# A change to a kernel

A Trainium2 kernel in Tile for eight cores. Each change is traced through the code before it is run; then its result is given, and at the end why.

## The inputs

From the reference program:

~~~python
kernel_name = 'mk_conv_preact_d4_conv_nchw16_r2_52a106'
~~~

The reference program's inputs, by name, type and shape, before any split over the cores:

~~~text
x: bfloat16 [8, 16, 64, 64]
L0_conv_W: bfloat16 [4, 4, 48, 48, 3, 3]
L0_conv_b: bfloat16 [4, 4, 48]
L1_conv_weight: bfloat16 [16, 16, 3, 3]
L2_conv_base_weight: bfloat16 [16, 16, 9, 9]
L2_conv_spline_weight: bfloat16 [16, 16, 9, 9, 8]
L2_conv_spline_scaler: bfloat16 [16, 16, 9, 9]
L2_conv_bias_weight: bfloat16 [16]
L3_conv_combinator: bfloat16 [16, 144]
L3_conv_bias: bfloat16 [16]
~~~

## The kernel

This version passes the check below. Parts that the changes do not touch are left out, as marked.

~~~python
import ml_dtypes
import numpy as np
import concourse.bass as bass
import concourse.tile as tile
from concourse import mybir
from concourse.kernels.custom_comms.mesh import tile_mesh_allgather_device
AF = mybir.ActivationFunctionType
ALU = mybir.AluOpType
F32 = mybir.dt.float32
BF = mybir.dt.bfloat16
F16 = mybir.dt.float16
PSUM = bass.MemoryType.PSUM
RIGHT, UP, DOWN = 0, 1, 2
GROUPS = {
    (0, 0): (DOWN, RIGHT), (0, 1): (DOWN, UP, RIGHT), (0, 2): (DOWN, UP, RIGHT), (0, 3): (UP, RIGHT),
    (1, 0): (DOWN, RIGHT), (1, 1): (DOWN, UP, RIGHT), (1, 2): (DOWN, UP, RIGHT), (1, 3): (UP, RIGHT),
    (2, 0): (DOWN, RIGHT), (2, 1): (DOWN, UP, RIGHT), (2, 2): (DOWN, UP, RIGHT), (2, 3): (UP, RIGHT),
    (3, 0): (DOWN,), (3, 1): (DOWN,), (3, 2): (DOWN,), (3, 3): (RIGHT,),
}
BASE = 12
RAWW = 168
NP = 27
SW = 68
# ... lines 24 to 27 left out
def parity_q(c, r):
    return (c + r + 1) % 2 == 1
def nmask(deltas, force0=()):
    m = np.zeros((128, 4), np.float32)
    for q, d in enumerate(deltas):
        for n in (-1, 0, 1, 2):
            for ys in range(2):
                ok = d is not None and 0 <= n + d + ys <= 2 and (q, n) not in force0
# ... lines 36 to 42 left out
def kernel(tc, ins, outs):
# ... lines 44 to 52 left out
    for p in range(128):
        for G in range(2):
            s = 4 * G + p // 32
            fconst[p, 256 + G] = 5.5 - (s + 2)
            fconst[p, 258 + G] = bspl6(5.5 - (s + 2))
# ... lines 58 to 66 left out
    for p in range(128):
        bc[p, 448 + p // 16 % 2 * 64 + p % 16 * 4 + p // 32] = 1.0
    bc[0, 256:272] = 1.0
    bc[1, 272:288] = 1.0
    bc[0, 288:352] = -1e30
    bc[1, 352:416] = -1e30
    with (
# ... lines 74 to 79 stand in the diff
        xs = sp.tile([128, 512], BF, name="xs")
        xE = sp.tile([128, 8, 64], BF, name="xE")
# ... lines 82 to 127 stand in the diff
        edgeTop = cb[:, 288:352]
# ... lines 129 to 173 stand in the diff
                    nc.vector.transpose(z[0:k, 2 - n, kx, 0:p1 - p0],
                                        bass.AP(a.tensor, a.offset, [a.ap[0], [RAWW, p1 - p0], [3, 2], [9, 16]]))
                dst = T[0:k, :, rd, 2 * p0:2 * p1, 16 * yo:16 * yo + 16]
                src = z[0:k, 2 - n, :, 0:p1 - p0].rearrange("p k a (b c) -> p k (a b) c", b=2)
                mask = cf[0:k, moff + 2 - n:moff + 3 - n]
                if act:
# ... lines 180 to 221 stand in the diff
            nc.tensor.matmul(bps[:], brep[:].rearrange("p a b -> p (a b)"), ident[0:48, 0:48], start=True, stop=True)
            bias = sp.tile([128, 48], F32, name="bias")
            nc.vector.tensor_copy(bias[:], bps[:])
            bcell = sp.tile([128, 48], F32, name="bcell")
# ... lines 226 to 268 stand in the diff
                bank = pp.tile([128, 512], F32, name="bank")
                steps = [(rd, kx) for rd in range(1 if packed(c, r) else 2) for kx in range(3)]
                if outq:
                    nc.tensor.matmul(bank[0:32, 0:64], edgeE[0:k], edgeTop[0:k], start=True, stop=False, skip_group_check=True)
                for st, (rd, kx) in enumerate(steps):
                    for q in range(4):
                        i = read_idx(c, r, rd) + 8 * q
                        nc.tensor.matmul(bank[32 * q:32 * q + 32, :], wblock(c, r, g, rd, kx), X[0:k, i:i + 8, 1 + kx:65 + kx],
                                         start=(st == 0 and not (outq and q == 0)), stop=(st == len(steps) - 1), skip_group_check=True)
                if (c, r) == (3, 3):
                    fin[0] = bank
                    return
                s = stg.tile([128, 8, 64], BF, name="stage", bufs=10)
# ... lines 282 to 288 stand in the diff
                bank = px.tile([128, 64], F32, name="xbank")
                steps = [(rd, kx) for rd in range(1 if packed(c, r) else 2) for kx in range(3)]
                for g in gs:
                    q = (DOWN, UP, RIGHT).index(g)
                    nc.tensor.matmul(bank[32 * q:32 * q + 32], edgeE[0:k], edgeBot[0:k], start=True, stop=False, skip_group_check=True)
                for st, (rd, kx) in enumerate(steps):
                    for g in gs:
                        q = (DOWN, UP, RIGHT).index(g)
                        i = read_idx(c, r, rd) + 32
                        nc.tensor.matmul(bank[32 * q:32 * q + 32], wblock(c, r, g, rd, kx), X[0:k, i:i + 1, 1 + kx:65 + kx],
                                         start=False, stop=(st == len(steps) - 1), skip_group_check=True)
                s = stg.tile([128, 1, 64], BF, name="xstage", bufs=6)
                qs = [(DOWN, UP, RIGHT).index(g) for g in gs]
                if len(gs) == 3:
                    nc.scalar.activation(s[0:96, 0], bank[0:96], AF.Relu, bias=bcell[0:96, c * 4 + r:c * 4 + r + 1])
                else:
# ... lines 305 to 427 stand in the diff
            return s
        h1, h2, h3 = padded("h1"), padded("h2"), padded("h3")
        def econv(dst, H, bd, of, first, last):
            mm = nc.tensor.matmul
            n = 0
            for kx in range(3):
                mm(dst[:], bd[:, 1, kx], H[:, :, kx:kx + 64], start=first and n == 0, stop=False, skip_group_check=True)
                n += 1
            for kx in range(3):
                mm(dst[:, 64:512], bd[:, 0, kx], H[:, 0:7, kx:kx + 64], start=False, stop=False, skip_group_check=True)
# ... lines 438 to 443 stand in the diff
            tc.tile_pool(name="pe", bufs=1, space=PSUM) as pe,
            tc.tile_pool(name="pq2", bufs=1, space=PSUM) as pq,
        ):
            def gn_coeffs(st, name, mat):
                gp = pq.tile([128, 2], F32, name="gp" + name, tag="small")
                nc.tensor.matmul(gp[:], mat, st[:], start=True, stop=True)
                mv = sp.tile([128, 2], F32, name="mv" + name)
                nc.vector.tensor_copy(mv[:], gp[:])
                var = sp.tile([128, 1], F32, name="var" + name)
                nc.vector.tensor_tensor(var[:], mv[:, 0:1], mv[:, 0:1], op=ALU.mult)
# ... lines 454 to 472 stand in the diff
            nc.scalar.activation(junk2[:], x2[:], AF.Square, accum_out=st2[:, 1:2])
            x2h = sp.tile([128, 512], BF, name="x2h")
            x2l = sp.tile([128, 512], BF, name="x2l")
            nc.vector.tensor_copy(x2h[:], x2[:])
            nc.vector.tensor_tensor(x2l[:], x2[:], x2h[:], op=ALU.subtract)
            XR = [pe.tile([128, 512], F32, name=f"XR{h}") for h in range(4)]
            for src, s in ((x2h, True), (x2l, False)):
                for h in range(4):
                    p = slice(32 * h, 32 * h + 32)
# ... lines 482 to 488 stand in the diff
            for G in range(2):
                nc.vector.scalar_tensor_tensor(bG[:, G:G + 1], nb2[:], 2.5, cf[:, 256 + G:257 + G], op0=ALU.mult, op1=ALU.add)
            nc.scalar.activation(h2[:, :, 1:65], v3(x2[:]), AF.Silu, scale=rstd2[:], bias=nb2[:])
            for h in range(4):
                for G in range(2):
                    v = wp.tile([128, 512], F16, name="v")
                    nc.scalar.activation(v[:], XR[h][:], AF.Abs, scale=scl[:], bias=bG[:, G:G + 1])
                    w = wp.tile([128, 512], F16, name="w")
                    u = wp.tile([128, 512], F16, name="u")
                    nc.vector.tensor_scalar(w[:], v[:], 2.0, 2.0, op0=ALU.min, op1=ALU.subtract)
                    nc.vector.tensor_scalar(u[:], v[:], 1.0, 1.0, op0=ALU.min, op1=ALU.subtract)
                    w2 = wp.tile([128, 512], F16, name="w2")
                    u2 = wp.tile([128, 512], F16, name="u2")
                    nc.scalar.activation(w2[:], w[:], AF.Square)
                    nc.scalar.activation(u2[:], u[:], AF.Square, scale=2.0)
                    w3 = wp.tile([128, 512], F16, name="w3")
                    u3 = wp.tile([128, 512], F16, name="u3")
                    nc.vector.tensor_tensor(w3[:], w2[:], w[:], op=ALU.mult)
# ... lines 507 to 525 stand in the diff
            nc.vector.tensor_copy(x3h[:], x3[:])
            nc.gpsimd.tensor_tensor(x3l[:], x3[:], x3h[:], op=ALU.subtract)
            acc3 = pe.tile([128, 512], F32, name="acc3", tag="acc")
            nc.tensor.matmul(acc3[:], perm, x3h[:], start=True, stop=False, skip_group_check=True)
            nc.tensor.matmul(acc3[:], perm, x3l[:], start=False, stop=False, skip_group_check=True)
            econv(acc3, h3, bd3, of3, False, True)
            y = sp.tile([64, 8, 2, 64], BF, name="y")
            nc.scalar.activation(y[:, :, 0], v3(acc3[0:64]), AF.Identity, bias=b3[0:64])
            nc.vector.tensor_scalar(y[:, :, 1], v3(acc3[64:128]), b3[64:128], None, op0=ALU.add)
        every = sp.tile([64, 8, 1024], BF, name="every")
        tile_mesh_allgather_device(tc, every[:], y[:].rearrange("p a b c -> p (a b c)"), "R p f -> S p R f", replica_groups=[list(range(8))])
        nc.sync.dma_start(out=out.rearrange("n c (h y) w -> (c h) n (y w)", h=4), in_=every[:])
~~~

## The check

Each version is built for the chip and then run in the instruction-level simulator with its race detector on. The run must end, and the outputs must be finite and agree with the reference within bounds. A version can fail by a data race, a semaphore race, a deadlock, NaN or inf, wrong values, a read of memory that it has not written, or a refusal by the build. The simulator fills memory that was never written with NaN and refuses most reads of bytes that still belong to an earlier tile. Tile gives a tile its slot at its first write; tiles of one tag take their slots in the order in which the code first writes them, while other ready work may be reordered; a deadlock over slots is found when the kernel is built.

## Change 1, to the kernel above

~~~diff
--- before.py
+++ after.py
@@ -74,6 +74,7 @@
         tc.tile_pool(name="s", bufs=1) as sp,
         tc.tile_pool(name="w", bufs=2) as wp,
         tc.tile_pool(name="stg", bufs=4) as stg,
+        tc.manual_schedule(),
     ):
         cb = sp.tile([128, 576], BF, name="cb")
         cf = sp.tile([128, 280], F32, name="cf")
@@ -82,46 +83,71 @@
         xQ = sp.tile([64, 32, 64], BF, name="xQ")
         bsrc = sp.tile([50, 16], BF, name="bsrc")
         raw = sp.tile([128, NP, RAWW], BF, name="raw")
+        raw1 = sp.tile([128, RAWW], BF, name="raw1")
+        raw1f = sp.tile([128, RAWW], BF, name="raw1f")
+        raw3 = sp.tile([128, 48 * 6], BF, name="raw3")
+        swt = sp.tile([128, 2, 9, 9, 8], BF, name="swt")
+        sct = sp.tile([128, 2, 9, 9], BF, name="sct")
+        bwt = sp.tile([128, 2, 9, 9], BF, name="bwt")
+        raw2 = sp.tile([128, 3, RAWW], BF, name="raw2")
+        warm = sp.tile([128, 1], F32, name="warm")
+        expo = sp.tile([128, 1], F32, name="expo")
         x_in = ins["x"]
+        xr = x_in[0].rearrange("c (t y) w -> y c t w", y=2)
+        Wrow = ins["L0_conv_W"].rearrange("c r (h o) i a b -> (c r h o) (i a b)", h=1)
+        def rep8(ap):
+            return bass.AP(ap.tensor, ap.offset, [[0, 8]] + [list(a) for a in ap.ap])
+        def wload(q, j, delta, p0, p1):
+            d0 = BASE - 3 * delta
+            nc.sync.dma_start(out=raw[32 * q:32 * q + 32, p0:p1, d0:d0 + 144],
+                              in_=Wrow[32 * p0:32 * p1, j * 144:j * 144 + 144].rearrange("(p k) f -> k p f", k=32))
         nc.vector.memset(raw[0:64, 0:6, 0:16], 0.0)
         nc.vector.memset(raw[0:64, 0:6, 150:RAWW], 0.0)
         nc.vector.memset(xQ[:, 0:32:31], 0.0)
-        warm = sp.tile([128, 1], F32, name="warm")
-        expo = sp.tile([128, 1], F32, name="expo")
         nc.vector.memset(expo[:], -0.5)
-        Wrow = ins["L0_conv_W"].rearrange("c r (h o) i a b -> (c r h o) (i a b)", h=1)
-        def wload(eng, q, j, delta, p0, p1):
-            d0 = BASE - 3 * delta
-            eng.dma_start(out=raw[32 * q:32 * q + 32, p0:p1, d0:d0 + 144],
-                          in_=Wrow[32 * p0:32 * p1, j * 144:j * 144 + 144].rearrange("(p k) f -> k p f", k=32))
-        xr = x_in[0].rearrange("c (t y) w -> y c t w", y=2)
+        nc.gpsimd.memset(raw[:, 6:NP, 0:16], 0.0)
+        nc.gpsimd.memset(raw[:, 6:NP, 150:RAWW], 0.0)
+        nc.gpsimd.memset(raw3[:], 0.0)
+        nc.gpsimd.memset(raw1f[:], 0.0)
+        nc.gpsimd.memset(raw2[:], 0.0)
         nc.sync.dma_start(out=xs[:], in_=x_in[0].rearrange("c (a y) w -> (c a) (y w)", a=8))
         nc.scalar.dma_start(out=xQ[16:32, 0:32], in_=xr[0])
         nc.scalar.dma_start(out=xQ[32:48, 0:32], in_=xr[1])
         nc.scalar.dma_start(out=cb[:], in_=const(bc, "cbf", bfn)[:])
         nc.scalar.activation(warm[:], expo[:], AF.Silu)
         nc.sync.dma_start(out=cf[:], in_=const(fconst, "cff")[:])
-        wload(nc.sync, 0, 0, 0, 0, 6)
-        wload(nc.sync, 1, 0, 2, 0, 6)
+        wload(0, 0, 0, 0, 6)
+        wload(1, 0, 2, 0, 6)
         nc.sync.dma_start(out=bsrc[0:48], in_=ins["L0_conv_b"].rearrange("c r (g o) -> (c r g) o", g=3))
         nc.sync.dma_start(out=xQ[0:16, 1:32], in_=xr[1, :, 0:31])
         nc.sync.dma_start(out=xQ[48:64, 0:31], in_=xr[0, :, 1:32])
-        nc.sync.dma_start(out=bsrc[48:49], in_=ins["L2_conv_bias_weight"].rearrange("(a o) -> a o", a=1))
-        nc.sync.dma_start(out=bsrc[49:50], in_=ins["L3_conv_bias"].rearrange("(a o) -> a o", a=1))
-        nc.gpsimd.memset(raw[:, 6:NP, 0:16], 0.0)
-        nc.gpsimd.memset(raw[:, 6:NP, 150:RAWW], 0.0)
         for c in range(1, 4):
             p0, p1 = 6 * c, 6 * c + 6
-            wload(nc.sync, 0, 0, 0, p0, p1)
-            wload(nc.sync, 1, 1, -1, p0, p1)
-            wload(nc.sync, 2, 2, 0, p0, p1)
-            wload(nc.sync, 3, 1, 1, p0, p1)
+            wload(0, 0, 0, p0, p1)
+            wload(1, 1, -1, p0, p1)
+            wload(2, 2, 0, p0, p1)
+            wload(3, 1, 1, p0, p1)
             if c == 1:
+                nc.sync.dma_start(out=swt[:].rearrange("p a b c d -> p (a b c d)"),
+                                  in_=ins["L2_conv_spline_weight"].rearrange("o (i j) k n s -> (o i) (j k n s)", j=2))
+                nc.sync.dma_start(out=sct[:].rearrange("p a b c -> p (a b c)"),
+                                  in_=ins["L2_conv_spline_scaler"].rearrange("o (i j) k n -> (o i) (j k n)", j=2))
+            if c == 2:
                 for q, j, delta in ((0, 0, 0), (1, 1, 0), (2, 0, 2), (3, 1, 2)):
                     d0 = BASE - 3 * delta
                     nc.sync.dma_start(
                         out=raw[32 * q:32 * q + 32, 24:27, d0:d0 + 144],
                         in_=ins["L0_conv_W"][1:4, 3, 0:32].rearrange("c o i a b -> o c (i a b)")[:, :, j * 144:j * 144 + 144])
+        nc.sync.dma_start(out=bwt[:].rearrange("p a b c -> p (a b c)"),
+                          in_=ins["L2_conv_base_weight"].rearrange("o (i j) k n -> (o i) (j k n)", j=2))
+        nc.sync.dma_start(out=bsrc[48:49], in_=ins["L2_conv_bias_weight"].rearrange("(a o) -> a o", a=1))
+        nc.sync.dma_start(out=bsrc[49:50], in_=ins["L3_conv_bias"].rearrange("(a o) -> a o", a=1))
+        nc.sync.dma_start(out=raw1[:, BASE:BASE + 144], in_=rep8(ins["L1_conv_weight"].rearrange("o i a b -> o (i a b)")))
+        nc.sync.dma_start(out=raw3[:, 96:240], in_=rep8(ins["L3_conv_combinator"][:, :]))
+        xv = x_in[0].rearrange("c (h t y) w -> h y c t w", h=4, y=2)
+        for h in range(4):
+            for y in range(2):
+                nc.sync.dma_start(out=xE[h * 32 + y * 16:h * 32 + y * 16 + 16], in_=xv[h, y])
         ident = cb[:, 0:128]
         repl = cb[:, 128:256]
         edgeE = cb[:, 256:288]
@@ -129,45 +155,20 @@
         edgeBot = cb[:, 352:416]
         gmat = cf[:, 128:256]
         perm = cb[:, 448:576]
-        raw1 = sp.tile([128, RAWW], BF, name="raw1")
-        raw3 = sp.tile([128, 48 * 6], BF, name="raw3")
-        swt = sp.tile([128, 2, 9, 9, 8], BF, name="swt")
-        sct = sp.tile([128, 2, 9, 9], BF, name="sct")
-        bwt = sp.tile([128, 2, 9, 9], BF, name="bwt")
-        raw1f = sp.tile([128, RAWW], BF, name="raw1f")
-        w1v = ins["L1_conv_weight"].rearrange("o i a b -> o (i a b)")
-        nc.sync.dma_start(out=sct[:].rearrange("p a b c -> p (a b c)"),
-                            in_=ins["L2_conv_spline_scaler"].rearrange("o (i j) k n -> (o i) (j k n)", j=2))
-        nc.sync.dma_start(out=swt[:].rearrange("p a b c d -> p (a b c d)"),
-                          in_=ins["L2_conv_spline_weight"].rearrange("o (i j) k n s -> (o i) (j k n s)", j=2))
-        nc.sync.dma_start(out=bwt[:].rearrange("p a b c -> p (a b c)"),
-                            in_=ins["L2_conv_base_weight"].rearrange("o (i j) k n -> (o i) (j k n)", j=2))
-        def rep8(ap):
-            return bass.AP(ap.tensor, ap.offset, [[0, 8]] + [list(a) for a in ap.ap])
-        nc.sync.dma_start(out=raw1[:, BASE:BASE + 144], in_=rep8(w1v))
-        nc.gpsimd.memset(raw3[:], 0.0)
-        nc.sync.dma_start(out=raw3[:, 96:240], in_=rep8(ins["L3_conv_combinator"][:, :]))
-        xv = x_in[0].rearrange("c (h t y) w -> h y c t w", h=4, y=2)
-        for h in range(4):
-            for y in range(2):
-                nc.sync.dma_start(out=xE[h * 32 + y * 16:h * 32 + y * 16 + 16], in_=xv[h, y])
         slab = {}
-        order = [[(c, t - 2 * c) for c in range(4) if 0 <= t - 2 * c < 4] for t in range(10)]
-        def make_slab(c, r, eng=nc.gpsimd):
-            s = sp.tile([128, 34, SW], BF, name=f"slab{c}{r}", tag=f"slab{c % 3}{r}")
+        def make_slab(c, r):
+            s = sp.tile([128, 34, SW], BF, name=f"slab{c}{r}", tag=f"slab{0 if c == 3 and r < 2 else c}{r}")
             slab[c, r] = s
             k = krows(c, r)
-            eng.memset(s[0:k, :, 1:67:65], 0.0)
-            eng.memset(s[0:k, 0:2, 2:66], 0.0)
-            eng.memset(s[0:k, 32:34, 2:66], 0.0)
+            nc.vector.memset(s[0:k, :, 1:67:65], 0.0)
+            nc.vector.memset(s[0:k, 0:2, 2:66], 0.0)
+            nc.vector.memset(s[0:k, 32:34, 2:66], 0.0)
             if r == 0 and c > 0:
                 nc.gpsimd.memset(s[64:96].rearrange("p a b -> p (a b)").bitcast(mybir.dt.uint32), 0)
-        make_slab(0, 0, nc.vector)
-        make_slab(0, 1)
         T = sp.tile([128, 3, 2, 2 * NP, 32], BF, name="T")
         def zbuild(k, p0, p1, moff, ns=(-1, 0, 1, 2), act=True):
-            z = wp.tile([128, 4, 3, 6, 32], BF, name="z")
-            for n in ns:
+            z = wp.tile([128, 4, 3, 6, 32], BF, name="z", bufs=2)
+            def block(n):
                 rd, yo = (0, 0 - n) if n < 1 else (1, 2 - n)
                 for kx in range(3):
                     a = raw[0:k, p0, BASE + 3 * n + kx:BASE + 3 * n + kx + 1]
@@ -180,42 +181,65 @@
                     nc.scalar.activation(dst, src, AF.Copy, scale=mask)
                 else:
                     nc.vector.tensor_scalar(dst, src, mask, None, op0=ALU.mult)
+            return [lambda n=n: block(n) for n in ns]
         def wblock(c, r, g, rd, kx):
             k = krows(c, r)
             it = 2 * (23 + c) + g if (c > 0 and r == 3) else c * 12 + r * 3 + g
             return T[0:k, kx, rd, it]
+        def build_e(name, src, base, st_u, st_kx, st_ci):
+            z = sp.tile([128, 4, 3, 32], BF, name="ze" + name)
+            t = sp.tile([128, 3, 3, 32], BF, name="te" + name)
+            def zero():
+                nc.gpsimd.memset(t[:].rearrange("p a b c -> p (a b c)").bitcast(mybir.dt.uint32), 0)
+            def block(bi, yo, n):
+                for kx in range(3):
+                    o = base + n * st_u + kx * st_kx
+                    a = src[:, o:o + 1]
+                    nc.vector.transpose(z[:, 2 - n, kx], bass.AP(a.tensor, a.offset, [a.ap[0], [st_u, 2], [st_ci, 16]]))
+                nc.scalar.activation(t[:, bi, :, 16 * yo:16 * yo + 16], z[:, 2 - n, :, 0:16], AF.Copy, scale=cf[:, 274 - n:275 - n])
+            return t, [zero] + [lambda b=b: block(*b) for b in ((0, 0, -1), (1, 0, 1), (1, 1, 0), (2, 1, 2))]
         with (
             tc.tile_pool(name="ps", bufs=5, space=PSUM) as pp,
             tc.tile_pool(name="psx", bufs=2, space=PSUM) as px,
             tc.tile_pool(name="ps1", bufs=1, space=PSUM) as pq,
         ):
-            def gn_coeffs(st, name, mat):
-                gp = pq.tile([128, 2], F32, name="gp" + name, tag="small")
-                nc.tensor.matmul(gp[:], mat, st[:], start=True, stop=True)
-                mv = sp.tile([128, 2], F32, name="mv" + name)
-                nc.vector.tensor_copy(mv[:], gp[:])
-                var = sp.tile([128, 1], F32, name="var" + name)
-                nc.vector.tensor_tensor(var[:], mv[:, 0:1], mv[:, 0:1], op=ALU.mult)
-                nc.vector.tensor_tensor(var[:], mv[:, 1:2], var[:], op=ALU.subtract)
-                nc.vector.tensor_scalar(var[:], var[:], 0.0, 1e-5, op0=ALU.max, op1=ALU.add)
-                rstd = sp.tile([128, 1], F32, name="rstd" + name)
-                pw = nc.gpsimd.tensor_tensor(rstd[:], var[:], expo[:], op=ALU.pow)
-                nb = sp.tile([128, 1], F32, name="nb" + name)
-                nc.vector.scalar_tensor_tensor(nb[:], mv[:, 0:1], -1.0, rstd[:], op0=ALU.mult, op1=ALU.mult)
-                return rstd, nb, pw
             junk = sp.tile([128, 512], BF, name="junk")
             junk2 = sp.tile([128, 512], BF, name="junk2")
             st0 = sp.tile([128, 2], F32, name="st0")
+            for cr in ((0, 0), (0, 1), (0, 2), (1, 0)):
+                make_slab(*cr)
             nc.vector.tensor_scalar(junk[:], xs[:], 1.0, 0.0, op0=ALU.mult, op1=ALU.add, accum_out=st0[:, 0:1])
             nc.scalar.activation(junk2[:], xs[:], AF.Square, accum_out=st0[:, 1:2])
-            rstd0, nb0, pow0 = gn_coeffs(st0, "0", cf[:, 0:128])
-            with tc.issue_after(pow0.ins):
-                for t in range(1, 6):
-                    for cr in order[t]:
-                        if cr[0] < 3 and cr not in slab:
-                            make_slab(*cr)
-                for cr in ((2, 2), (2, 3)):
-                    make_slab(*cr)
+            gp = pq.tile([128, 2], F32, name="gp0", tag="small")
+            nc.tensor.matmul(gp[:], cf[:, 0:128], st0[:], start=True, stop=True)
+            for cr in ((0, 3), (1, 1), (1, 2), (1, 3)):
+                make_slab(*cr)
+            mv = sp.tile([128, 2], F32, name="mv0")
+            nc.vector.tensor_copy(mv[:], gp[:])
+            var = sp.tile([128, 1], F32, name="var0")
+            nc.vector.tensor_tensor(var[:], mv[:, 0:1], mv[:, 0:1], op=ALU.mult)
+            nc.vector.tensor_tensor(var[:], mv[:, 1:2], var[:], op=ALU.subtract)
+            nc.vector.tensor_scalar(var[:], var[:], 0.0, 1e-5, op0=ALU.max, op1=ALU.add)
+            rstd0 = sp.tile([128, 1], F32, name="rstd0")
+            nc.gpsimd.tensor_tensor(rstd0[:], var[:], expo[:], op=ALU.pow)
+            zA = zbuild(64, 0, 2, 260, (-1, 0), False)
+            zA[0]()
+            nb0 = sp.tile([128, 1], F32, name="nb0")
+            nc.vector.scalar_tensor_tensor(nb0[:], mv[:, 0:1], -1.0, rstd0[:], op0=ALU.mult, op1=ALU.mult)
+            s00 = slab[0, 0]
+            def norm(eng, p, a, b):
+                dst, src, sc, bi = s00[p, 1 + a:1 + b, 2:66], xQ[p, a:b], rstd0[p], nb0[p]
+                if eng is nc.scalar:
+                    eng.activation(dst, src, AF.Identity, scale=sc, bias=bi)
+                else:
+                    eng.tensor_scalar(dst, src, sc, bi, op0=ALU.mult, op1=ALU.add)
+            norm(nc.scalar, slice(0, 64), 0, 10)
+            norm(nc.vector, slice(0, 64), 10, 25)
+            norm(nc.scalar, slice(0, 64), 25, 31)
+            norm(nc.gpsimd, slice(0, 32), 31, 32)
+            norm(nc.gpsimd, slice(32, 48), 31, 32)
+            nc.vector.memset(s00[0:16, 1:2, 2:66], 0.0)
+            zA[1]()
             bps = pq.tile([128, 48], F32, name="bps", tag="small")
             brep = sp.tile([48, 8, 16], BF, name="brep")
             nc.vector.tensor_copy(brep[:], bsrc[0:48].unsqueeze(1).to_broadcast([48, 8, 16]))
@@ -226,43 +250,40 @@
             for q in range(3):
                 p = slice(32 * q, 32 * q + 32)
                 nc.vector.tensor_copy(bcell[p, 0:16], bias[p, 0:48].rearrange("p (c g) -> p g c", g=3)[:, (DOWN, UP, RIGHT)[q]])
-            zbuild(64, 0, 2, 260, (-1, 0), False)
-            s00 = slab[0, 0]
-            for a, b, on_act in ((0, 9, True), (9, 18, False), (18, 25, True), (25, 31, False)):
-                if on_act:
-                    nc.scalar.activation(s00[0:64, 1 + a:1 + b, 2:66], xQ[:, a:b], AF.Identity, scale=rstd0[0:64], bias=nb0[0:64])
-                else:
-                    nc.vector.tensor_scalar(s00[0:64, 1 + a:1 + b, 2:66], xQ[:, a:b], rstd0[0:64], nb0[0:64], op0=ALU.mult, op1=ALU.add)
-            nc.vector.tensor_scalar(s00[0:32, 32:33, 2:66], xQ[0:32, 31:32], rstd0[0:32], nb0[0:32], op0=ALU.mult, op1=ALU.add)
-            nc.vector.tensor_scalar(s00[32:48, 32:33, 2:66], xQ[32:48, 31:32], rstd0[32:48], nb0[32:48], op0=ALU.mult, op1=ALU.add)
-            nc.vector.memset(s00[0:16, 1:2, 2:66], 0.0)
-            zbuild(64, 2, 6, 260, (-1, 0), False)
+            for f in zbuild(64, 2, 6, 260, (-1, 0), False):
+                f()
+            for cr in ((2, 0), (2, 1), (2, 2), (2, 3)):
+                make_slab(*cr)
             def read_idx(c, r, rd):
                 return (1 if parity_q(c, r) else 0) + rd
+            V, P, A, D = nc.vector, nc.gpsimd, nc.scalar, nc.sync
             def targets(c, r, g):
-                outq = not parity_q(c, r)
                 if g == UP:
                     d = (c + 1, r - 1)
                     base = 2 if parity_q(*d) else 1
-                    return [(d, 1, base, nc.vector), (d, 3, base - 1, nc.gpsimd)]
+                    return [(d, 1, base, (V, V, V, V)), (d, 3, base - 1, (P, P, V, V))]
                 d = (c + 1, r) if g == RIGHT else (c, r + 1)
                 if d[0] == 0:
-                    return [(d, 0, 1, nc.vector), (d, 1, 0, nc.vector)]
+                    return [(d, 0, 1, (V, V, V, V)), (d, 1, 0, (A, A, V, V))]
+                e = (D, D, D, D) if g == RIGHT else (V, V, V, V)
                 if d[1] == 3:
                     q = 0 if g == RIGHT else 1
-                    return [(d, q, 1, nc.sync if g == RIGHT else nc.vector), (d, q + 2, 0, nc.sync if g == RIGHT else nc.gpsimd)]
-                return [(d, 0 if g == RIGHT else 2, 1, nc.sync if g == RIGHT else nc.vector)]
-            def place(c, r, g, src, p0, n):
-                for d, q, base, eng in targets(c, r, g):
+                    return [(d, q, 1, e), (d, q + 2, 0, (P, P, V, V) if e[0] is V else e)]
+                return [(d, 0 if g == RIGHT else 2, 1, e)]
+            def place(c, r, g, src, p0, n, ch):
+                for d, q, base, engs in targets(c, r, g):
+                    eng = engs[ch]
                     lo = max(base + p0, 0)
                     hi = min(base + p0 + n, 34)
                     sk = lo - base - p0
-                    if eng is nc.sync:
-                        eng.dma_start(out=slab[d][32 * q:32 * q + 32, lo:hi, 2:66], in_=src[:, sk:sk + hi - lo])
+                    dst, val = slab[d][32 * q:32 * q + 32, lo:hi, 2:66], src[:, sk:sk + hi - lo]
+                    if eng is D:
+                        eng.dma_start(out=dst, in_=val)
+                    elif eng is A:
+                        eng.copy(dst, val)
                     else:
-                        last[eng] = eng.tensor_copy(slab[d][32 * q:32 * q + 32, lo:hi, 2:66], src[:, sk:sk + hi - lo])
+                        eng.tensor_copy(dst, val)
             fin = [None]
-            last = {}
             def rounds(c, r, g):
                 k, X = krows(c, r), slab[c, r]
                 outq = not parity_q(c, r)
@@ -282,7 +303,7 @@
                 it = c * 12 + r * 3 + g
                 nc.scalar.activation(s[:].rearrange("p a b -> p (a b)"), bank[:], AF.Relu, bias=bias[:, it:it + 1])
                 for q in range(4):
-                    place(c, r, g, s[32 * q:32 * q + 32], 8 * q, 8)
+                    place(c, r, g, s[32 * q:32 * q + 32], 8 * q, 8, q)
             def extras(c, r):
                 k, X = krows(c, r), slab[c, r]
                 gs = [g for g in (DOWN, UP, RIGHT) if g in GROUPS[c, r]]
@@ -305,123 +326,102 @@
                     for q in qs:
                         nc.scalar.activation(s[32 * q:32 * q + 32, 0], bank[32 * q:32 * q + 32], AF.Relu, bias=bcell[32 * q:32 * q + 32, c * 4 + r:c * 4 + r + 1])
                 for g, q in zip(gs, qs):
-                    place(c, r, g, s[32 * q:32 * q + 32], 32, 1)
+                    place(c, r, g, s[32 * q:32 * q + 32], 32, 1, 3)
             xb = sp.tile([128, 512], F32, name="xb")
             negb = sp.tile([128, 1], F32, name="negb")
-            prep = {
-                0: lambda: zbuild(128, 6, 9, 268),
-                1: lambda: zbuild(128, 9, 12, 268),
-                2: lambda: (zbuild(128, 24, 27, 264, (-1, 0)), zbuild(128, 12, 15, 268)),
-                3: lambda: zbuild(128, 15, 18, 268),
-                4: lambda: zbuild(128, 18, 23, 268),
-            }
-            for t in range(10):
-                if t == 5:
-                    b2 = sp.tile([128, 1], F32, name="b2")
-                    b3 = sp.tile([128, 1], F32, name="b3")
-                    brow = sp.tile([50, 2, 8, 16], BF, name="brow")
-                    nc.vector.tensor_copy(brow[:, 0], bsrc[:].unsqueeze(1).to_broadcast([50, 8, 16]))
-                    nc.vector.tensor_copy(brow[:, 1].rearrange("p a b -> p (a b)").rearrange("p (y o h) -> p y o h", y=2, h=4), bsrc[:].unsqueeze(1).unsqueeze(3).to_broadcast([50, 2, 16, 4]))
-                    for i, b in ((0, b2), (1, b3)):
-                        bp = pq.tile([128, 1], F32, name=f"b{i}p", tag="small")
-                        nc.tensor.matmul(bp[:], brow[:, i].rearrange("p a b -> p (a b)"), ident[0:50, 48 + i:49 + i], start=True, stop=True)
-                        nc.scalar.copy(b[:], bp[:])
-                if t == 6:
-                    nc.gpsimd.tensor_scalar(xb[:], xE[:].rearrange("p a b -> p (a b)"), bias[:, 45:46], None, op0=ALU.add)
-                    nc.gpsimd.tensor_scalar(negb[:], bias[:, 45:46], -1.0, None, op0=ALU.mult)
-                if t == 4:
-                    for r in range(4):
-                        make_slab(3, r)
-                cells = order[t]
-                for g in (DOWN, UP):
-                    for cr in cells:
-                        if g in GROUPS[cr]:
-                            rounds(*cr, g)
-                for cr in cells:
+            b2 = sp.tile([128, 1], F32, name="b2")
+            b3 = sp.tile([128, 1], F32, name="b3")
+            brow = sp.tile([50, 2, 8, 16], BF, name="brow")
+            def late_bias():
+                nc.vector.tensor_copy(brow[:, 0], bsrc[:].unsqueeze(1).to_broadcast([50, 8, 16]))
+                nc.vector.tensor_copy(brow[:, 1].rearrange("p a b -> p (a b)").rearrange("p (y o h) -> p y o h", y=2, h=4), bsrc[:].unsqueeze(1).unsqueeze(3).to_broadcast([50, 2, 16, 4]))
+                for i, b in ((0, b2), (1, b3)):
+                    bp = pq.tile([128, 1], F32, name=f"b{i}p", tag="small")
+                    nc.tensor.matmul(bp[:], brow[:, i].rearrange("p a b -> p (a b)"), ident[0:50, 48 + i:49 + i], start=True, stop=True)
+                    nc.scalar.copy(b[:], bp[:])
+            def x_plus_bias():
+                nc.gpsimd.tensor_scalar(xb[:], xE[:].rearrange("p a b -> p (a b)"), bias[:, 45:46], None, op0=ALU.add)
+                nc.gpsimd.tensor_scalar(negb[:], bias[:, 45:46], -1.0, None, op0=ALU.mult)
+            swp = sp.tile([128, 2, 9, 9, 8], F32, name="swp")
+            red = sp.tile([128, 9, 2, 9], F32, name="red")
+            redb = sp.tile([128, 9, 2, 9], BF, name="redb")
+            dsw = nc.dram_tensor("dsw", [128, 162], BF)
+            def spl_mul(j):
+                nc.gpsimd.tensor_tensor(swp[:, j].rearrange("p k n s -> p (k n) s"), swt[:, j].rearrange("p k n s -> p (k n) s"),
+                                        sct[:, j].rearrange("p k n -> p (k n)").unsqueeze(2).to_broadcast([128, 81, 8]), op=ALU.mult)
+            def spl_red(j, a, b):
+                nc.vector.tensor_reduce(red[:, a:b, j], swp[:, j, :, :, a:b].rearrange("p k n s -> p s n k"), axis=mybir.AxisListType.X, op=ALU.add)
+            def spl_out():
+                for j in range(2):
+                    nc.vector.tensor_reduce(red[:, 8, j], bwt[:, j].rearrange("p k n -> p n k"), axis=mybir.AxisListType.X, op=ALU.add)
+                nc.vector.tensor_scalar(redb[:, 0:8], red[:, 0:8], 1.0 / 6.0, None, op0=ALU.mult)
+                nc.vector.tensor_copy(redb[:, 8], red[:, 8])
+                nc.sync.dma_start(out=dsw[:], in_=redb[:].rearrange("p a b c -> p (a b c)"))
+                da = dsw[:]
+                for G in range(2):
+                    for q in range(4):
+                        nc.sync.dma_start(out=raw2[32 * q:32 * q + 32, G, BASE:BASE + 144].rearrange("p (i e) -> p i e", i=8),
+                                          in_=bass.AP(da.tensor, da.offset + 18 * (4 * G + q), [[0, 2], [8 * 162, 16], [162, 8], [1, 18]]))
+                nc.sync.dma_start(out=raw2[:, 2, BASE:BASE + 144].rearrange("p (i e) -> p i e", i=8),
+                                  in_=bass.AP(da.tensor, da.offset + 18 * 8, [[0, 8], [8 * 162, 16], [162, 8], [1, 18]]))
+            def flip1():
+                for j in range(9):
+                    nc.gpsimd.tensor_copy(raw1f[:, BASE + j:BASE + j + 136:9], raw1[:, BASE + 8 - j:BASE + 8 - j + 136:9])
+            te1, w1 = build_e("1", raw1f, BASE, 3, 1, 9)
+            te3, w3 = build_e("3", raw3, 96, 48, 16, 1)
+            t2 = [build_e(f"2{i}", raw2[:, i], BASE, 3, 1, 9) for i in range(3)]
+            bd3 = sp.tile([128, 3, 3, 128], BF, name="bd3")
+            of3 = sp.tile([128, 2, 3, 128], BF, name="of3")
+            def bd3_zero():
+                nc.gpsimd.memset(bd3[:].rearrange("p a b c -> p (a b c)").bitcast(mybir.dt.uint32), 0)
+                nc.gpsimd.memset(of3[:].rearrange("p a b c -> p (a b c)").bitcast(mybir.dt.uint32), 0)
+            def bd3_fill(q):
+                p = slice(32 * q, 32 * q + 32)
+                def cols(ap, h):
+                    return ap.rearrange("p k (y c h) -> p k y c h", y=2, h=4)[:, :, :, :, h]
+                def halves(ap):
+                    return ap.rearrange("p k (y c) -> p k y c", y=2)
+                for bi in range(3):
+                    nc.gpsimd.tensor_copy(cols(bd3[p, bi], q), halves(te3[p, bi]))
+                if q < 3:
+                    nc.gpsimd.tensor_copy(cols(of3[p, 0], q + 1), halves(te3[p, 0]))
+                if q > 0:
+                    nc.gpsimd.tensor_copy(cols(of3[p, 1], q - 1), halves(te3[p, 2]))
+            FS = [sp.tile([128, 34, 66], BF, name=f"fs{G}") for G in range(2)]
+            def fs_pads():
+                for G, f in enumerate(FS):
+                    v0 = cf[:, 258 + G:259 + G]
+                    nc.vector.tensor_copy(f[:, 0:34:33, :], v0.unsqueeze(2).to_broadcast([128, 2, 66]))
+                    nc.vector.tensor_copy(f[:, 1:33, 0:66:65], v0.unsqueeze(2).to_broadcast([128, 32, 2]))
+            prep = (zbuild(128, 6, 9, 268) + zbuild(128, 9, 12, 268) + zbuild(128, 12, 15, 268)
+                    + [lambda: [make_slab(3, r) for r in range(4)]]
+                    + zbuild(128, 24, 27, 264, (-1, 0)) + zbuild(128, 15, 18, 268)
+                    + [lambda: spl_mul(0), lambda: spl_mul(1)] + zbuild(128, 18, 23, 268)
+                    + [fs_pads, lambda: spl_red(0, 0, 4), lambda: spl_red(0, 4, 8), lambda: spl_red(1, 0, 4), lambda: spl_red(1, 4, 8), spl_out,
+                       flip1, late_bias]
+                    + w1 + [x_plus_bias, bd3_zero] + w3 + [lambda q=q: bd3_fill(q) for q in range(4)]
+                    + t2[2][1] + t2[0][1] + t2[1][1])
+            plan = [((0, 0), "D", 2), ((0, 0), "R", 2), ((0, 1), "D", 1), ((0, 1), "U", 1), ((0, 1), "x", 0), ((0, 1), "R", 1),
+                    ((0, 2), "D", 1), ((1, 0), "D", 1), ((0, 2), "U", 1), ((1, 0), "x", 0), ((0, 2), "R", 1), ((1, 0), "R", 1),
+                    ((0, 3), "U", 2), ((1, 1), "D", 2), ((0, 3), "x", 0), ((1, 1), "U", 2), ((0, 3), "R", 2), ((1, 1), "R", 2),
+                    ((1, 2), "D", 2), ((2, 0), "D", 2), ((1, 2), "U", 2), ((1, 2), "x", 0), ((2, 0), "R", 2), ((1, 2), "R", 2),
+                    ((1, 3), "U", 2), ((2, 1), "D", 2), ((2, 1), "U", 2), ((2, 1), "x", 0), ((1, 3), "R", 2), ((2, 1), "R", 2),
+                    ((2, 2), "D", 2), ((3, 0), "D", 2), ((2, 2), "U", 2), ((3, 0), "x", 0), ((2, 3), "U", 2), ((2, 3), "x", 0), ((2, 2), "R", 2),
+                    ((3, 1), "D", 2), ((2, 3), "R", 2), ((3, 2), "D", 2), ((3, 2), "x", 0), ((3, 3), "R", 99)]
+            for cr, what, n in plan:
+                if what == "x":
                     if not parity_q(*cr):
                         extras(*cr)
-                for cr in cells:
-                    if RIGHT in GROUPS[cr]:
-                        rounds(*cr, RIGHT)
-                if t in prep:
-                    prep[t]()
-                if t == 3:
-                    anchors = dict(last)
+                else:
+                    rounds(*cr, {"D": DOWN, "U": UP, "R": RIGHT}[what])
+                for f in prep[:n]:
+                    f()
+                prep = prep[n:]
             fin = fin[0]
             x1 = sp.tile([128, 512], F32, name="x1")
             st1 = sp.tile([128, 2], F32, name="st1")
             nc.vector.scalar_tensor_tensor(x1[:], fin[:], negb[:], xb[:], op0=ALU.max, op1=ALU.add, accum_out=st1[:, 0:1])
             nc.scalar.activation(junk2[:], x1[:], AF.Square, accum_out=st1[:, 1:2])
-        def build_e(name, src, base, st_u, st_kx, st_ci, wrap, rows_last=False):
-            z = sp.tile([128, 4, 3, 32], BF, name="ze" + name)
-            for n in (-1, 0, 1, 2):
-                for kx in range(3):
-                    a = src[:, base + n * st_u + kx * st_kx:base + n * st_u + kx * st_kx + 1]
-                    nc.vector.transpose(z[:, 2 - n, kx], bass.AP(a.tensor, a.offset, [a.ap[0], [st_u, 2], [st_ci, 16]]))
-                nc.vector.tensor_scalar(z[:, 2 - n], z[:, 2 - n], cf[:, 274 - n:275 - n], None, op0=ALU.mult)
-            bd = sp.tile([128, 3, 3, 128], BF, name="bd" + name)
-            of = sp.tile([128, 2, 3, 128], BF, name="of" + name)
-            nc.gpsimd.memset(bd[:].rearrange("p a b c -> p (a b c)").bitcast(mybir.dt.uint32), 0)
-            nc.gpsimd.memset(of[:].rearrange("p a b c -> p (a b c)").bitcast(mybir.dt.uint32), 0)
-            def cols(q, yo):
-                if rows_last:
-                    return slice(64 * yo + q, 64 * yo + q + 61, 4)
-                return slice(32 * q + 16 * yo, 32 * q + 16 * yo + 16)
-            for q in range(4):
-                p = slice(32 * q, 32 * q + 32)
-                for bi, yo, n in ((0, 0, -1), (1, 0, 1), (1, 1, 0), (2, 1, 2)):
-                    nc.gpsimd.tensor_copy(bd[p, bi, :, cols(q, yo)], z[p, 2 - n, :, 0:16])
-                for o, yo, n, dq in ((0, 0, -1, 1), (1, 1, 2, -1)):
-                    if 0 <= q + dq < 4 or wrap:
-                        nc.gpsimd.tensor_copy(of[p, o, :, cols((q + dq) % 4, yo)], z[p, 2 - n, :, 0:16])
-            return bd, of
-        with tc.issue_after(anchors[nc.vector].ins), tc.issue_after(anchors[nc.gpsimd].ins):
-            nc.gpsimd.memset(raw1f[:], 0.0)
-            for j in range(9):
-                nc.gpsimd.tensor_copy(raw1f[:, BASE + j:BASE + j + 136:9], raw1[:, BASE + 8 - j:BASE + 8 - j + 136:9])
-            bd1, of1 = build_e("1", raw1f, BASE, 3, 1, 9, True)
-            bd3, of3 = build_e("3", raw3, 96, 48, 16, 1, False, True)
-            swp = sp.tile([128, 2, 9, 9, 8], F32, name="swp")
-            for j in range(2):
-                nc.gpsimd.tensor_tensor(swp[:, j].rearrange("p k n s -> p (k n) s"), swt[:, j].rearrange("p k n s -> p (k n) s"),
-                                        sct[:, j].rearrange("p k n -> p (k n)").unsqueeze(2).to_broadcast([128, 81, 8]), op=ALU.mult)
-            red = sp.tile([128, 9, 2, 9], F32, name="red")
-            redb = sp.tile([128, 9, 2, 9], BF, name="redb")
-            for j in range(2):
-                nc.vector.tensor_reduce(red[:, 0:8, j], swp[:, j].rearrange("p k n s -> p s n k"), axis=mybir.AxisListType.X, op=ALU.add)
-                nc.vector.tensor_reduce(red[:, 8, j], bwt[:, j].rearrange("p k n -> p n k"), axis=mybir.AxisListType.X, op=ALU.add)
-            nc.vector.tensor_scalar(redb[:, 0:8], red[:, 0:8], 1.0 / 6.0, None, op0=ALU.mult)
-            nc.vector.tensor_copy(redb[:, 8], red[:, 8])
-            dsw = nc.dram_tensor("dsw", [128, 162], BF)
-            nc.sync.dma_start(out=dsw[:], in_=redb[:].rearrange("p a b c -> p (a b c)"))
-            raw2 = sp.tile([128, 3, RAWW], BF, name="raw2")
-            nc.gpsimd.memset(raw2[:], 0.0)
-            da = dsw[:]
-            for G in range(2):
-                for q in range(4):
-                    nc.sync.dma_start(out=raw2[32 * q:32 * q + 32, G, BASE:BASE + 144].rearrange("p (i e) -> p i e", i=8),
-                                      in_=bass.AP(da.tensor, da.offset + 18 * (4 * G + q), [[0, 2], [8 * 162, 16], [162, 8], [1, 18]]))
-            nc.sync.dma_start(out=raw2[:, 2, BASE:BASE + 144].rearrange("p (i e) -> p i e", i=8),
-                              in_=bass.AP(da.tensor, da.offset + 18 * 8, [[0, 8], [8 * 162, 16], [162, 8], [1, 18]]))
-            Z2 = sp.tile([128, 2, 4, 3, 32], BF, name="Z2")
-            T2 = sp.tile([128, 2, 3, 3, 32], BF, name="T2")
-            nc.gpsimd.memset(T2[:].rearrange("p a b c d -> p (a b c d)").bitcast(mybir.dt.uint32), 0)
-            for G in range(2):
-                for n in (-1, 0, 1, 2):
-                    for kx in range(3):
-                        o = BASE + 3 * n + kx
-                        a = raw2[:, G, o:o + 1]
-                        nc.vector.transpose(Z2[:, G, 2 - n, kx], bass.AP(a.tensor, a.offset, [a.ap[0], [3, 2], [9, 16]]))
-                for bi, yo, n in ((0, 0, -1), (1, 0, 1), (1, 1, 0), (2, 1, 2)):
-                    nc.vector.tensor_scalar(T2[:, G, bi, :, 16 * yo:16 * yo + 16], Z2[:, G, 2 - n, :, 0:16], cf[:, 274 - n:275 - n], None, op0=ALU.mult)
-            bd2, of2 = build_e("2", raw2[:, 2], BASE, 3, 1, 9, False)
-            FS = []
-            for G in range(2):
-                f = sp.tile([128, 34, 66], BF, name=f"fs{G}")
-                FS.append(f)
-                v0 = cf[:, 258 + G:259 + G]
-                nc.vector.tensor_copy(f[:, 0:34:33, :], v0.unsqueeze(2).to_broadcast([128, 2, 66]))
-                nc.vector.tensor_copy(f[:, 1:33, 0:66:65], v0.unsqueeze(2).to_broadcast([128, 32, 2]))
         def padded(name):
             s = sp.tile([128, 8, 66], BF, name=name)
             nc.gpsimd.memset(s[:, :, 0:66:65], 0.0)
@@ -438,6 +438,25 @@
                 mm(dst[:, 0:448], bd[:, 2, kx], H[:, 1:8, kx:kx + 64], start=False, stop=False, skip_group_check=True)
                 mm(dst[:, 0:64], of[:, 0, kx], H[:, 7:8, kx:kx + 64], start=False, stop=False, skip_group_check=True)
                 mm(dst[:, 448:512], of[:, 1, kx], H[:, 0:1, kx:kx + 64], start=False, stop=last and kx == 2, skip_group_check=True)
+        def econv_t(dst, H, te, wrap, first, last):
+            mm = nc.tensor.matmul
+            def tap(qi, qo, bi, kx, a, b, col, **kw):
+                mm(dst[32 * qo:32 * qo + 32, 64 * col:64 * (col + b - a)], te[32 * qi:32 * qi + 32, bi, kx],
+                   H[32 * qi:32 * qi + 32, a:b, kx:kx + 64], start=kw.get("start", False), stop=kw.get("stop", False), skip_group_check=True)
+            for kx in range(3):
+                for q in range(4):
+                    tap(q, q, 1, kx, 0, 8, 0, start=first and kx == 0)
+            for kx in range(3):
+                for q in range(4):
+                    tap(q, q, 0, kx, 0, 7, 1)
+                for q in range(4):
+                    if q < 3 or wrap:
+                        tap(q, (q + 1) % 4, 0, kx, 7, 8, 0)
+                for q in range(4):
+                    if q > 0 or wrap:
+                        tap(q, (q + 3) % 4, 2, kx, 0, 1, 7)
+                for q in range(4):
+                    tap(q, q, 2, kx, 1, 8, 0, stop=last and kx == 2)
         def v3(ap):
             return ap.rearrange("p (a b) -> p a b", b=64)
         with (
@@ -454,19 +473,19 @@
                 nc.vector.tensor_tensor(var[:], mv[:, 1:2], var[:], op=ALU.subtract)
                 nc.vector.tensor_scalar(var[:], var[:], 0.0, 1e-5, op0=ALU.max, op1=ALU.add)
                 rstd = sp.tile([128, 1], F32, name="rstd" + name)
-                pw = nc.gpsimd.tensor_tensor(rstd[:], var[:], expo[:], op=ALU.pow)
+                nc.gpsimd.tensor_tensor(rstd[:], var[:], expo[:], op=ALU.pow)
                 nb = sp.tile([128, 1], F32, name="nb" + name)
                 nc.vector.scalar_tensor_tensor(nb[:], mv[:, 0:1], -1.0, rstd[:], op0=ALU.mult, op1=ALU.mult)
-                return rstd, nb, pw
+                return rstd, nb
             def normed(H, x, rstd, nb):
                 nc.scalar.activation(H[:, 0:4, 1:65], v3(x[:, 0:256]), AF.Identity, scale=rstd[:], bias=nb[:])
                 nc.vector.tensor_scalar(H[:, 4:8, 1:65], v3(x[:, 256:512]), rstd[:], nb[:], op0=ALU.mult, op1=ALU.add)
-            rstd1, nb1, _ = gn_coeffs(st1, "1", gmat)
+            rstd1, nb1 = gn_coeffs(st1, "1", gmat)
             normed(h1, x1, rstd1, nb1)
             nc.vector.tensor_copy(h1[:, :, 0:1], h1[:, :, 64:65])
             nc.vector.tensor_copy(h1[:, :, 65:66], h1[:, :, 1:2])
             acc1 = pe.tile([128, 512], F32, name="acc1", tag="acc")
-            econv(acc1, h1, bd1, of1, True, True)
+            econv_t(acc1, h1, te1, True, True, True)
             x2 = sp.tile([128, 512], F32, name="x2")
             st2 = sp.tile([128, 2], F32, name="st2")
             nc.vector.scalar_tensor_tensor(x2[:], acc1[:], 1.0, x1[:], op0=ALU.mult, op1=ALU.add, accum_out=st2[:, 0:1])
@@ -482,7 +501,7 @@
                     nc.tensor.matmul(XR[h][:], repl[p], src[p], start=s, stop=not s)
             x2b = sp.tile([128, 512], F32, name="x2b")
             nc.gpsimd.tensor_scalar(x2b[:], x2[:], b2[:], None, op0=ALU.add)
-            rstd2, nb2, _ = gn_coeffs(st2, "2", gmat)
+            rstd2, nb2 = gn_coeffs(st2, "2", gmat)
             scl = sp.tile([128, 1], F32, name="scl")
             nc.vector.tensor_scalar(scl[:], rstd2[:], 2.5, None, op0=ALU.mult)
             bG = sp.tile([128, 2], F32, name="bG")
@@ -507,19 +526,19 @@
                     nc.vector.tensor_tensor(u3[:], u2[:], u[:], op=ALU.mult)
                     nc.vector.tensor_tensor(FS[G][:, 1 + 8 * h:9 + 8 * h, 1:65], v3(u3[:]), v3(w3[:]), op=ALU.subtract)
             acc2 = pe.tile([128, 512], F32, name="acc2", tag="acc")
-            econv(acc2, h2, bd2, of2, True, False)
+            econv_t(acc2, h2, t2[2][0], False, True, False)
             for G in range(2):
                 for bi in range(3):
                     for kx in range(3):
                         for h in range(4):
                             i = 8 * h + bi
-                            nc.tensor.matmul(acc2[32 * h:32 * h + 32, :], T2[:, G, bi, kx], FS[G][:, i:i + 8, kx:kx + 64],
+                            nc.tensor.matmul(acc2[32 * h:32 * h + 32, :], t2[G][0][:, bi, kx], FS[G][:, i:i + 8, kx:kx + 64],
                                              start=False, stop=(G == 1 and bi == 2 and kx == 2), skip_group_check=True)
             x3 = sp.tile([128, 512], F32, name="x3")
             st3 = sp.tile([128, 2], F32, name="st3")
             nc.vector.scalar_tensor_tensor(x3[:], acc2[:], 1.0, x2b[:], op0=ALU.mult, op1=ALU.add, accum_out=st3[:, 0:1])
             nc.scalar.activation(junk2[:], x3[:], AF.Square, accum_out=st3[:, 1:2])
-            rstd3, nb3, _ = gn_coeffs(st3, "3", gmat)
+            rstd3, nb3 = gn_coeffs(st3, "3", gmat)
             normed(h3, x3, rstd3, nb3)
             x3h = sp.tile([128, 512], BF, name="x3h")
             x3l = sp.tile([128, 512], BF, name="x3l")
~~~

### Trace

1. Hunks in order.
- Pools: `tc.manual_schedule()` is entered.
- Loads: `raw1`, `raw1f`, `raw3`, `swt`, `sct`, `bwt`, `raw2` are declared early. Memsets precede the DMAs, all of which go out first.
- Slabs: the tag becomes `slab{0 if c == 3 and r < 2 else c}{r}`, 14 slots instead of 12. Edge memsets move to VectorE.
- `zbuild` returns closures, with `z` at bufs=2. The new `build_e` makes a compact `te` [128,3,3,32].
- Start: group-norm coefficients are inlined, and `norm` spreads slab (0,0) over three engines.
- `place` takes a chunk number and an engine per chunk.
- The `t` loop becomes `prep` (closures) and `plan` (cells).
- Tail: bd1/of1, bd2/of2 and T2 give way to `te1`, `t2`. `econv_t` writes `acc1` and `acc2` with 32-row taps.

2. Does the fixed order still place every input before it is read? DOWN feeds (c,r+1), UP feeds (c+1,r-1), RIGHT feeds (c+1,r). First trips: (0,0) D,R, then (0,1) D,U,x,R; (0,2) follows (0,1) D and x. (1,0) follows (0,0)R and (0,1)U,x. Middle: (1,2) follows (0,2)R, (1,1)D, (0,3)U,x; (2,1) follows (1,1)R, (2,0)D, (1,2)U,x. Last: (3,2) follows (2,2)R, (3,1)D, (2,3)U,x; (3,3) follows (2,3)R, (3,2)D,x. Extras belong to even c+r+1: (0,1),(0,3),(1,0),(1,2),(2,1),(2,3),(3,0),(3,2), and each has an "x". The GROUPS entries are all present.

3. Are weights ready? `prep` indices: pairs 6-9 are 0-3, 9-12 are 4-7, 12-15 are 8-11, slabs 12, pairs 24-27 are 13-14, 15-18 are 15-18, multiplications 19-20, 18-23 are 21-24. Four items are done after (0,0)R, so (1,0)D (it=14, pair 7) is served. By (1,0)R twelve are done, so (2,0)D (pair 13) is served. By (1,1)R, 22 are done, covering (1,3) (pairs 24-25) and (2,2) (pairs 15-16). By (2,0)D 26 are done, so (3,0)D (pair 19) is served. The final 99 empties the list.

4. Can a slot wait reach forward? `make_slab(3, r)` is item 12, run after `((0, 3), "U", 2)`. Slabs (0,0) and (0,1) had their last reads at (0,0)R and (0,1)R, earlier in the text. The first placement into column 3 is from (2,0)R, later. The `z` tiles are first written in list order, each finished before the next. PSUM is 5+2+1 banks. `gp0` has its last read in `mv` before `bps` is written. All these waits point backward, so no deadlock is visible.

5. Space: two more slabs add 2*4624=9248 bytes, and the five ze/te pairs are 6720. Removed are bd/of twice (7680), Z2 (1536), T2 (1152) and three old ze (2304). Net growth is 3296 bytes. The large tiles add up to roughly 170 KiB, well clear of 208 KiB.

6. Slab (0,0): rows 0-9 ScalarE, 10-24 VectorE, 25-30 ScalarE, then row 31 on GpSimd for partitions 0-31 and 32-47. Partitions 48-63 keep the zeros of `s[0:k, 32:34, 2:66]`. The later `nc.vector.memset(s00[0:16, 1:2, 2:66], 0.0)` overlaps a ScalarE write, a write-after-write pair that Tile orders. GpSimd touches only SBUF here.

7. Compact weights: for `raw3`, n=2, kx=2 the last column is 96+96+32+48+15=287 of 288. For `raw1f`, n=-1 starts at 9, inside the memset bytes. Is the unset half of `te` read? Yes, and `zero()` writes it first. Mask columns 274-n run 272-275, as before. `bd3_fill` column (y,c,h) is 64y+4c+h, equal to the old slice; zero halves copy zeros. `raw2` is zeroed before the DMAs from `dsw`.

8. `econv_t` arithmetic: bi 1 writes all columns, bi 0 rows 0:7 into 64:512, bi 2 rows 1:8 into 0:448. The off-diagonals use H row 7 into 0:64 and H row 0 into 448:512. These match `econv`. The first four taps each start their own quadrant, so no later start clears a partial sum. In serial order the values are right.

9. Are the taps ordered against each other on the PE array? `tap` takes `te[32 * qi:32 * qi + 32, bi, kx]` and writes `dst[32 * qo:32 * qo + 32, ...]`: tile position (32qi, 32qo). All of `acc1` is one bank. For kx=0, bi 0, the taps go 0→0, 1→1, 2→2, 3→3, then 0→1, 1→2, 2→3, 3→0. So 1→1 from row tile 1 writes quadrant 1 at columns 64:512, and three instructions later 0→1 from row tile 0 writes quadrant 1 of the same bank at columns 0:64.

10. Does queue order close it? The Trainium skill, on its TensorE page, says matmuls in different row groups run concurrently, starting about 4 ns apart and completing in program order. A 448-column tap lasts far longer than three such starts. Its PSUM page says different row tiles cannot access one bank at the same time, that software must synchronise them, and that a shared bank and quadrant raised a collision. Completion order does not keep the accesses apart. Tile gives two TensorE instructions queue order only, and a bank shared across row tiles is exactly where that is insufficient. Nothing between the taps waits.

11. Did the older code do this? `econv` used K=128 for `acc1` and `acc2`, occupying every row group. `XR` uses row tiles but one PSUM tile for each h. `rounds` varies only the output quadrant, with rows 0:k. The access is therefore new. `acc2` repeats it with `wrap` false: 0→1 still follows 1→1.

12. Weighing: schedule, slots, weights and arithmetic all close. The one open place is `econv_t`, where different row tiles accumulate into one bank and quadrant with nothing ordering them. Whether the detector models concurrent row tiles is not settled by the printed lines, and a serial simulation would give right values. The forecast is a PSUM bank conflict, first met at `acc1`, with considerable doubt.

Verdict before the run: it fails with a data race (chance of passing: 49 in 100).

### Result

The version failed with a data race.

~~~text
concourse.bass_interp.WorkerRaceCondition: Worker process crashed during simulation: 1 (exit code 1), 2 (exit code 1), 3 (exit code 1), 4 (exit code 1), 5 (exit code 1), 6 (exit code 1), 7 (exit code 1), 8 (exit code 1)
Worker 1 raised bass_rust.PsumBankConflict: PSUM bank conflict (core 0): PE WRITE(acc1_1708) and the earlier PE WRITE(acc1_1708) both use PSUM bank 0, partitions 32-63, and nothing orders them: the earlier instruction is PE instruction #1538 and engine PE is only synchronized with PE instructions through #1510. PSUM collision: two Tensor Engine matmuls from different row tiles (stationary operands at SBUF partitions 32 and 0, tiling mode 32x32) write the same PSUM bank quadrant (partitions 32-63 and 32-63) without ordering. The PE array runs different row tiles of one tiling mode concurrently; [cut]
Prior Instruction I-1722 :  PE Matmult out=[dt.float32@acc1_1708_set+16448:[[512, 32], [1, 448]]] in=[dt.bfloat16@h1_1680_set+16896:[[528, 32], [66, 7], [1, 64]], dt.bfloat16@te1_292_set+9216:[[288, 32], [1, 32]]] start_tensor_calc=False stop_tensor_calc=False tile_size=(32, 32) tile_position=(32, 32) ldweights=False  layer=timed_kernel
Current Instruction I-1725 :  PE Matmult out=[dt.float32@acc1_1708_set+16384:[[512, 32], [1, 64]]] in=[dt.bfloat16@h1_1680_set+462:[[528, 32], [1, 64]], dt.bfloat16@te1_292_set:[[288, 32], [1, 32]]] start_tensor_calc=False stop_tensor_calc=False tile_size=(32, 32) tile_position=(0, 32) ldweights=False  layer=timed_kernel
Prior Instruction Traceback:
File "kernel.py", line 488, in kernel
econv_t(acc1, h1, te1, True, True, True)
File "kernel.py", line 451, in econv_t
tap(q, q, 0, kx, 0, 7, 1)
File "kernel.py", line 444, in tap
mm(dst[32 * qo:32 * qo + 32, 64 * col:64 * (col + b - a)], te[32 * qi:32 * qi + 32
~~~

## Trying a fix

Steps 9 and 10 found this: prior I-1722 is tap 1→1 (tile position (32, 32)), current I-1725 is tap 0→1 (position (0, 32)), both writing `acc1` bank 0, partitions 32-63. A repair must feed each output quadrant from one row tile, in `acc2` too; neighbour rows copied into the quadrant supply that.

~~~diff
--- before.py
+++ after.py
@@ -441,7 +441,15 @@
         def econv_t(dst, H, te, wrap, first, last):
             mm = nc.tensor.matmul
+            halo = sp.tile([128, 2, 66], BF, name="halo")
+            for q in range(4):
+                if q < 3 or wrap:
+                    d = (q + 1) % 4
+                    nc.vector.tensor_copy(halo[32 * d:32 * d + 32, 0:1, :], H[32 * q:32 * q + 32, 7:8, :])
+                if q > 0 or wrap:
+                    d = (q + 3) % 4
+                    nc.scalar.copy(halo[32 * d:32 * d + 32, 1:2, :], H[32 * q:32 * q + 32, 0:1, :])
             def tap(qi, qo, bi, kx, a, b, col, **kw):
                 mm(dst[32 * qo:32 * qo + 32, 64 * col:64 * (col + b - a)], te[32 * qi:32 * qi + 32, bi, kx],
-                   H[32 * qi:32 * qi + 32, a:b, kx:kx + 64], start=kw.get("start", False), stop=kw.get("stop", False), skip_group_check=True)
+                   kw.get("src", H)[32 * qi:32 * qi + 32, a:b, kx:kx + 64], start=kw.get("start", False), stop=kw.get("stop", False), skip_group_check=True)
             for kx in range(3):
                 for q in range(4):
@@ -452,8 +460,8 @@
                 for q in range(4):
                     if q < 3 or wrap:
-                        tap(q, (q + 1) % 4, 0, kx, 7, 8, 0)
+                        tap((q + 1) % 4, (q + 1) % 4, 0, kx, 0, 1, 0, src=halo)
                 for q in range(4):
                     if q > 0 or wrap:
-                        tap(q, (q + 3) % 4, 2, kx, 0, 1, 7)
+                        tap((q + 3) % 4, (q + 3) % 4, 2, kx, 1, 2, 7, src=halo)
                 for q in range(4):
                     tap(q, q, 2, kx, 1, 8, 0, stop=last and kx == 2)
~~~

Every tap now has equal row and column tile positions, so each quadrant of `acc1` and `acc2` is written from one row tile in queue order. The weights of `te1` and `t2[2]` repeat in all four quadrants, so the moved edge taps keep their values. The halo adds 264 bytes. The remaining risks are the 128-row spline matmuls that follow the 32-row taps in `acc2`, if the detector does not treat the mode change as ordering, and a second fault in the tail that the first one hid. Chance of passing: 77 in 100.

The patched version passed the check.

The pass confirms that feeding each quadrant's 32-row taps from one row tile cures the reported conflict; the patched version was not run on a chip. The moved edge taps need equal weights in all quadrants: the replicating DMAs are printed, the mask's columns are not, so that part was inferred. "each quadrant of `acc1` and `acc2` is written from one row tile" omits the K=128 spline matmuls of `acc2`. "A repair must feed each output quadrant from one row tile" is too strict: giving each row tile its own PSUM tile and adding the results afterwards would also remove the conflict. Edge taps now wait for copies.

## Why change 1 failed

The rule goes by bank and quadrant, so disjoint columns do not help: two TensorE writes from different row tiles of one tiling mode into one need an order that the queue does not give. It comes from the Trainium skill's PSUM page. Before the change, `econv` used K=128, which occupies every row group.

A chip would be affected too: that page measured error 1004 at four or more columns, and wrong sums at one or two. It also quotes AWS forbidding different row tiles to access one bank at the same time, with no exception for quadrants, whereas the message complains by quadrant. The diagonal taps still share a bank, and the pass settles nothing there.

The trace in hindsight. The forecast of the trace was right. Step 9 decided it, and step 10 closed off queue order correctly. Two counts are false. Step 3 has "(1,3) (pairs 24-25)": UP and RIGHT give it = 49 and 48, so pair 24 alone. Step 5 has "roughly 170 KiB, well clear of 208 KiB": the printed tiles, with 14 slabs, both `z` slots, ten stages, `every` and the doubled F16 tiles, come to about 200 KiB, so room is narrow, though the 264 bytes of `halo` fitted. Its net growth of 3296 bytes is right. The failing run settles step 12's doubt whether concurrent row tiles are modelled.

To carry over. When a K=128 matmul is split into 32-row taps, list the row tile and the output quadrant of each tap: two row tiles of one tiling mode writing one PSUM bank quadrant need ordering, even at disjoint columns.
